# A change to a kernel

A Trainium2 kernel in Tile. Each change is traced through the code before it is run; then its result is given, and at the end why.

## The kernel

This version passes the check below.

~~~python
from contextlib import ExitStack
import concourse.bass as bass
import concourse.tile as tile
from concourse import mybir
from concourse.masks import make_identity
from concourse._compat import with_exitstack
F32 = mybir.dt.float32
I32 = mybir.dt.int32
AF = mybir.ActivationFunctionType
ALU = mybir.AluOpType
AX = mybir.AxisListType
P = 128
GROUPS = 32
EPS = 1e-5
HEADS0, D0 = 4, 64
HEADS1, D1 = 8, 32
TB = 512
HALF = P // 2
DEN_MAX = 1e25
DEN_MIN = 1e-20
class Later:
    def __init__(self):
        self.queue = []
    def after(self, steps, fn):
        self.queue.append([steps, fn])
    def tick(self):
        due = []
        for q in self.queue:
            q[0] -= 1
        due = [q for q in self.queue if q[0] <= 0]
        self.queue = [q for q in self.queue if q[0] > 0]
        for _, fn in due:
            fn()
    def flush(self):
        while self.queue:
            self.tick()
@with_exitstack
def kernel_body(
    ctx: ExitStack,
    tc: tile.TileContext,
    x: bass.AP,
    w_proj: bass.AP,
    b_proj: bass.AP,
    w_out: bass.AP,
    b_out: bass.AP,
    gn1_w: bass.AP,
    gn1_b: bass.AP,
    gn2_w: bass.AP,
    gn2_b: bass.AP,
    qkv_wT: bass.AP,
    proj_wT: bass.AP,
    proj_b: bass.AP,
    phys_bias: bass.AP,
    mlp_w1T: bass.AP,
    mlp_b1: bass.AP,
    mlp_w2T: bass.AP,
    mlp_b2: bass.AP,
    out: bass.AP,
):
    nc = tc.nc
    B, C, S = x.shape
    HID = mlp_w1T.shape[1]
    CC = C // P
    SB = S // P
    NT = S // TB
    HC = HID // P
    GSZ = C // GROUPS
    const = ctx.enter_context(tc.tile_pool(name="const", bufs=1))
    wp = const.tile([P, CC, 3, HEADS0, D0], F32, name="wp")
    for t in (1, 0, 2):
        for cc in range(CC):
            (nc.gpsimd if cc else nc.scalar).dma_start(
                wp[:, cc, t],
                w_proj[cc * P : (cc + 1) * P, :].rearrange(
                    "p (h t d) -> p t h d", t=3, d=D0
                )[:, t],
            )
    bp = b_proj.rearrange("(g i t d) -> i t d g", i=2, t=3, d=D0)
    bqk = const.tile([P, 3, HEADS0 // 2], F32, name="bqk")
    for i in range(2):
        for t in range(3):
            nc.gpsimd.dma_start(bqk[i * D0 : (i + 1) * D0, t, :], bp[i, t])
    pb = const.tile([P, HEADS1], F32, name="pb")
    nc.gpsimd.dma_start(pb, phys_bias.partition_broadcast(P))
    def load_vec(v, n, name):
        t = const.tile([P, n], F32, name=name)
        nc.gpsimd.dma_start(t, v.rearrange("(c p) -> p c", p=P))
        return t
    bo = load_vec(b_out, CC, "bo")
    g1w = load_vec(gn1_w, CC, "g1w")
    g1b = load_vec(gn1_b, CC, "g1b")
    g2w = load_vec(gn2_w, CC, "g2w")
    g2b = load_vec(gn2_b, CC, "g2b")
    pjb = load_vec(proj_b, CC, "pjb")
    m1b = load_vec(mlp_b1, HC, "m1b")
    m2b = load_vec(mlp_b2, CC, "m2b")
    def load_mat(w, name):
        k, n = w.shape
        t = const.tile([P, k // P, n], F32, name=name)
        nc.scalar.dma_start(t, w.rearrange("(c p) n -> p c n", p=P))
        return t
    wo = load_mat(w_out, "wo")
    wq = load_mat(qkv_wT, "wq")
    wpj = load_mat(proj_wT, "wpj")
    w1 = load_mat(mlp_w1T, "w1")
    w2 = load_mat(mlp_w2T, "w2")
    ident = const.tile([P, P], F32, name="ident")
    make_identity(nc, ident)
    gind = const.tile([P, P // GSZ], F32, name="gind")
    nc.vector.tensor_reduce(
        gind, ident.rearrange("p (g j) -> p g j", j=GSZ), AX.X, ALU.add
    )
    gavg = const.tile([P, P // GSZ, GSZ], F32, name="gavg")
    nc.vector.tensor_scalar(
        gavg,
        gind.unsqueeze(2).to_broadcast([P, P // GSZ, GSZ]),
        1.0 / GSZ,
        None,
        ALU.mult,
    )
    gavg = gavg.rearrange("p g j -> p (g j)")
    mhalf = const.tile([P, CC], F32, name="mhalf")
    nc.gpsimd.memset(mhalf, -0.5)
    ones = const.tile([P, D0], F32, name="ones")
    nc.gpsimd.memset(ones, 1.0)
    ebias = const.tile([P, HEADS1], F32, name="ebias")
    nc.scalar.activation(ebias, pb, AF.Exp)
    eones = const.tile([P, HEADS1, D1], F32, name="eones")
    nc.vector.tensor_copy(eones, ebias.unsqueeze(2).to_broadcast([P, HEADS1, D1]))
    bvo = const.tile([P, CC], F32, name="bvo")
    in_range = const.tile([P, 1], I32, name="in_range")
    with ExitStack() as first:
        first_pass(
            first, tc, x, out,
            dict(
                wp=wp, bqk=bqk, pb=pb, bo=bo, g1w=g1w, g1b=g1b, g2w=g2w,
                g2b=g2b, pjb=pjb, m1b=m1b, m2b=m2b, wo=wo, wq=wq, wpj=wpj, w1=w1,
                w2=w2, ident=ident, gavg=gavg, mhalf=mhalf, ones=ones, eones=eones,
                bvo=bvo,
                in_range=in_range,
            ),
        )
    good = nc.values_load(in_range[0:1, 0:1], min_val=0, max_val=1)
    with tc.If(good == 0):
        with ExitStack() as again:
            general_pass(
                again, tc, x, out,
                dict(
                    wp=wp, bqk=bqk, pb=pb, bo=bo, g1w=g1w, g1b=g1b, g2w=g2w,
                    g2b=g2b, pjb=pjb, m1b=m1b, m2b=m2b, wo=wo, wq=wq, wpj=wpj, w1=w1,
                    w2=w2, ident=ident, gavg=gavg, mhalf=mhalf, b_proj=b_proj,
                ),
            )
def first_pass(ctx, tc, x, out, k):
    nc = tc.nc
    B, C, S = x.shape
    CC, SB, NT = C // P, S // P, S // TB
    HC = k["w1"].shape[2] // P
    later = Later()
    act = ctx.enter_context(tc.tile_pool(name="act", bufs=1))
    work = ctx.enter_context(tc.tile_pool(name="work", bufs=2))
    small = ctx.enter_context(tc.tile_pool(name="small", bufs=2))
    ps_s = ctx.enter_context(
        tc.tile_pool(name="ps_s", bufs=1, space=bass.MemoryType.PSUM)
    )
    ps_a = ctx.enter_context(
        tc.tile_pool(name="ps_a", bufs=2, space=bass.MemoryType.PSUM)
    )
    turn, kept = [0], set()
    dram = ctx.enter_context(
        tc.tile_pool(name="dram", bufs=4, space=bass.MemoryType.DRAM)
    )
    def wide(name, n=None):
        while n is None:
            if turn[0] not in kept:
                n = turn[0]
            turn[0] = (turn[0] + 1) % 3
        return ps_s.tile([P, 2, TB], F32, tag=f"s{n}", name=name)
    def bank(name):
        return ps_a.tile([P, TB], F32, tag="acc", name=name)
    dsum, isum = (act.tile([P, 4 * TB // P], F32, name=n) for n in ("dsum", "isum"))
    for tot in (dsum, isum):
        nc.gpsimd.memset(tot, 0.0)
    def load_x(b):
        t = act.tile([P, CC, S], F32, tag="x", name=f"x_{b}", bufs=3)
        for cc in range(CC):
            nc.sync.dma_start(t[:, cc, :], x[b, cc * P : (cc + 1) * P, :])
        return t
    cols = [P]
    def product(o, w, r, **flags):
        for c0 in range(0, P, cols[0]):
            sl = slice(c0, c0 + cols[0])
            nc.tensor.matmul(o[sl], w[:, sl], r, **flags)
    def denominators(key, d, n, waits, then):
        w = 4 * TB // P
        spread = work.tile([P, w], F32, tag="spread", name=f"sp_{key}", bufs=2)
        row = dram.tile([4 * TB // n, n], F32, tag="row", name=f"row_{key}", bufs=4)
        full = work.tile([P, CC * TB], F32, tag="full", name=f"rd_{key}", bufs=1)[:, :n]
        nc.sync.dma_start(spread, d[::32].rearrange("p (a b) -> p a b", b=w))
        def invert():
            inverse = work.tile([P, w], F32, tag="inverse", name=f"inv_{key}", bufs=2)
            nc.vector.reciprocal(inverse, spread)
            nc.sync.dma_start(row.rearrange("r (a b) -> (r a) b", b=w), inverse)
            nc.gpsimd.tensor_add(dsum, dsum, spread)
            nc.gpsimd.tensor_add(isum, isum, inverse)
            num = P * n // (4 * TB)
            for r in range(P // num):
                nc.sync.dma_start(
                    full[r * num : (r + 1) * num], row[r].partition_broadcast(num)
                )
            later.after(waits[1], lambda: then(full))
        later.after(waits[0], invert)
    def den_copy(key, den):
        d = work.tile([P, TB], F32, tag="d", name=f"d_{key}", bufs=1)
        nc.scalar.copy(d, den)
        return d
    def attention_a(b, qT, kT, v, project):
        key, D, lag = f"a_{b}", D0, 2
        items = [(t, c) for t in range(NT) for c in range(CC)]
        units = [(i, kb) for i in range(len(items)) for kb in range(SB)]
        res = act.tile([P, CC, S], F32, tag="res", name=f"res_{key}")
        accs, held, sums = {}, {}, {}
        def scores(i, kb):
            t, c = items[i]
            s = wide(f"s_{key}_{i}_{kb}")
            for g in range(2):
                for h in range(0, P, HALF):
                    nc.tensor.matmul(
                        s[h : h + HALF, g, :],
                        kT[g * D : (g + 1) * D, c, kb * P + h : kb * P + h + HALF],
                        qT[g * D : (g + 1) * D, c, t * TB : (t + 1) * TB],
                        start=True,
                        stop=True,
                    )
            e = work.tile([P, 2, TB], F32, tag="e", name=f"e_{key}_{i}_{kb}", bufs=8)
            nc.scalar.activation(e, s, AF.Exp, scale=float(D) ** -0.5)
            return i, kb, e
        def weigh(i, kb, e):
            t, c = items[i]
            if kb == 0:
                if i % 2:
                    kept.add(2)
                    acc = wide(f"acc_{key}_{i}", 2)
                    accs[i] = [acc[:, h, :] for h in range(2)]
                else:
                    accs[i] = [bank(f"acc_{key}_{i}_{h}") for h in range(2)]
            for h in range(2):
                for g in range(2):
                    nc.tensor.matmul(
                        accs[i][h][g * D : (g + 1) * D, :],
                        v[h * HALF : (h + 1) * HALF, kb, c * 2 + g],
                        e[h * HALF : (h + 1) * HALF, g, :],
                        start=(kb == 0),
                        stop=(kb == SB - 1),
                    )
            if kb == 0:
                held[i] = e
                return
            if kb == 1:
                sums[i] = work.tile([P, 2, TB], F32, tag="es", name=f"es_{key}_{i}", bufs=4)
            nc.vector.tensor_add(sums[i], held[i] if kb == 1 else sums[i], e)
            if kb == SB - 1:
                r = res[:, c, t * TB : (t + 1) * TB]
                one, two = accs.pop(i)
                nc.scalar.copy(r, one)
                nc.vector.tensor_add(r, r, two)
                kept.discard(2)
                if c == CC - 1:
                    later.after(1, lambda: normalise(t))
        def normalise(t):
            half = TB // 2
            den = wide(f"den_{key}_{t}")[:, 0, :]
            for c in range(CC):
                for g in range(2):
                    for h in range(2):
                        j = (2 * g + h) * 32
                        nc.tensor.matmul(
                            den[j : j + 32, c * half : (c + 1) * half],
                            k["ones"][:, :32],
                            sums[t * CC + c][:, g, h * half : (h + 1) * half],
                            start=True,
                            stop=True,
                        )
            denominators(
                f"{key}_{t}", den_copy(f"{key}_{t}", den), CC * TB,
                (2, 5) if t < NT - 1 else (1, 1),
                lambda full: scale(t, full),
            )
        def scale(t, full):
            r = res[:, :, t * TB : (t + 1) * TB]
            halves = [
                y.rearrange(form, c=CC, h=2)
                for y, form in ((r, "p c (h q) -> p c h q"), (full, "p (h c q) -> p c h q"))
            ]
            nc.vector.tensor_mul(halves[0], *halves)
            later.after(1 if t < NT - 1 else 4, lambda: project(t, res))
        cols[0] = 32
        pending = []
        for n, u in enumerate(units):
            pending.append(scores(*u))
            if n >= lag:
                weigh(*pending.pop(0))
            yield
        for p in pending:
            weigh(*p)
            if p is pending[-1]:
                cols[0] = P
            yield
    def attention_b(b, qT, kT, v, project):
        key, D = f"b_{b}", D1
        G = P // D
        items = [(t, c) for c in range(CC) for t in range(NT)]
        units = [(i, kb) for i in range(len(items)) for kb in range(SB)]
        res = {}
        accs, held, sums = {}, {}, {}
        def scores(i, kb):
            t, c = items[i]
            tiles = [wide(f"s_{key}_{i}_{kb}_{n}") for n in range(G // 2)]
            for g in range(G):
                for h in range(0, P, HALF):
                    nc.tensor.matmul(
                        tiles[g // 2][h : h + HALF, g % 2, :],
                        kT[g * D : (g + 1) * D, c, kb * P + h : kb * P + h + HALF],
                        qT[g * D : (g + 1) * D, c, t * TB : (t + 1) * TB],
                        start=True,
                        stop=True,
                    )
            es = []
            for n, s in enumerate(tiles):
                e = work.tile(
                    [P, 2, TB], F32, tag="e", name=f"e_{key}_{i}_{kb}_{n}", bufs=8
                )
                nc.scalar.activation(e, s, AF.Exp, scale=float(D) ** -0.5)
                es.append(e)
            return i, kb, es
        def weigh(i, kb, es):
            t, c = items[i]
            if kb == 0:
                accs[i] = bank(f"acc_{key}_{i}")
            for g in range(G):
                nc.tensor.matmul(
                    accs[i][g * D : (g + 1) * D, :],
                    v[:, kb, c * G + g],
                    es[g // 2][:, g % 2, :],
                    start=(kb == 0),
                    stop=(kb == SB - 1),
                )
            if kb == 0:
                held[i] = es
                return
            if kb == 1:
                sums[i] = [
                    work.tile([P, 2, TB], F32, tag="es", name=f"es_{key}_{i}_{n}", bufs=4)
                    for n in range(G // 2)
                ]
            for n, e in enumerate(es):
                d = sums[i][n]
                nc.vector.tensor_add(d, held[i][n] if kb == 1 else d, e)
            if kb == SB - 1:
                if t not in res:
                    res[t] = act.tile(
                        [P, CC, TB], F32, tag="res1" if t else "res", name=f"res_{key}_{t}"
                    )
                r = res[t][:, c, :]
                nc.scalar.copy(r, accs.pop(i))
                last = i == len(items) - 1
                later.after(1 if last else 2, lambda: normalise(i, r, last))
        def normalise(i, r, last):
            t, c = items[i]
            den = bank(f"den_{key}_{i}")
            for g in range(G):
                nc.tensor.matmul(
                    den[g * D : (g + 1) * D, :],
                    k["eones"][:, c * G + g],
                    sums[i][g // 2][:, g % 2, :],
                    start=True,
                    stop=True,
                )
            denominators(
                f"{key}_{i}", den_copy(f"{key}_{i}", den), TB,
                ((3, 5) if b + 1 < B else (1, 1)) if last else (2, 2),
                lambda full: scale(i, r, last, full),
            )
        def scale(i, r, last, full):
            t, c = items[i]
            nc.vector.tensor_mul(r, r, full)
            if c == CC - 1:
                wait = (10 if b + 1 < B else 1) if last else 1
                later.after(wait, lambda: project(t, res[t]))
        cols[0] = D
        pending = None
        for u in units:
            now = scores(*u)
            if pending:
                weigh(*pending)
            pending = now
            yield
        weigh(*pending)
        yield
        cols[0] = P
    def out_proj(key, w, nk, src, bias, xs, t, stats):
        ps = wide(f"{key}_{t}")
        for co in range(CC):
            for kc in range(nk):
                product(
                    ps[:, co, :],
                    w[:, kc, co * P : (co + 1) * P],
                    src(kc),
                    start=(kc == 0),
                    stop=(kc == nk - 1),
                )
        for co in range(CC):
            y = xs[:, co, t * TB : (t + 1) * TB]
            nc.vector.scalar_tensor_tensor(
                y, ps[:, co, :], bias[:, co : co + 1], y, ALU.add, ALU.add
            )
            if stats is not None:
                nc.vector.bn_stats(stats[:, co, t, :], y)
    def group_norm(key, src, stats, gw, gb, tag, out_tile, wait):
        st = {}
        def averages(name, src):
            ps = wide(name)
            if cols[0] == P:
                product(ps[:, 0, :CC], k["gavg"], src, start=True, stop=True)
                return [(slice(0, P), ps[:, 0, :CC])]
            halves = [slice(h, h + HALF) for h in range(0, P, HALF)]
            for n, sl in enumerate(halves):
                nc.tensor.matmul(
                    ps[sl, n, :CC], k["gavg"][sl, sl], src[sl], start=True, stop=True
                )
            return [(sl, ps[sl, n, :CC]) for n, sl in enumerate(halves)]
        def means():
            mv = small.tile([P, CC, 2], F32, tag="mv", name=f"mv_{key}")
            for cc in range(CC):
                nc.vector.bn_aggr(mv[:, cc, :], stats[:, cc].rearrange("p t k -> p (t k)"))
            mean_c = small.tile([P, CC], F32, tag="mean_c", name=f"mean_c_{key}")
            nc.vector.tensor_copy(mean_c, mv[:, :, 0])
            st.update(mv=mv, mean_c=mean_c)
            later.after(wait, variances)
        def variances():
            mean = small.tile([P, CC], F32, tag="mean", name=f"mean_{key}")
            for sl, ps in averages(f"gm_{key}", st["mean_c"]):
                nc.vector.tensor_copy(mean[sl], ps)
            dv = small.tile([P, CC], F32, tag="dv", name=f"dv_{key}")
            nc.vector.tensor_sub(dv, st["mean_c"], mean)
            nc.vector.tensor_mul(dv, dv, dv)
            tv = small.tile([P, CC], F32, tag="tv", name=f"tv_{key}")
            nc.vector.tensor_add(tv, dv, st["mv"][:, :, 1])
            st.update(mean=mean, tv=tv)
            later.after(1 if cols[0] == P else 2, apply)
        def apply():
            rstd = small.tile([P, CC], F32, tag="rstd", name=f"rstd_{key}")
            for sl, ps in averages(f"gv_{key}", st["tv"]):
                nc.vector.tensor_scalar(rstd[sl], ps, EPS, None, ALU.add)
            nc.gpsimd.tensor_tensor(rstd, rstd, k["mhalf"], ALU.pow)
            a = small.tile([P, CC], F32, tag="ga", name=f"ga_{key}")
            nc.vector.tensor_mul(a, rstd, gw)
            ma = small.tile([P, CC], F32, tag="gma", name=f"gma_{key}")
            nc.vector.tensor_mul(ma, st["mean"], a)
            c = small.tile([P, CC], F32, tag="gc", name=f"gc_{key}")
            nc.vector.tensor_sub(c, gb, ma)
            y = act.tile([P, CC, S], F32, tag=tag, name=f"gn_{key}")
            out_tile.append(y)
            for t in range(NT):
                sl = slice(t * TB, (t + 1) * TB)
                for cc in range(CC):
                    nc.vector.tensor_scalar(
                        y[:, cc, sl], src[:, cc, sl],
                        a[:, cc : cc + 1], c[:, cc : cc + 1], ALU.mult, ALU.add,
                    )
        means()
    def qkv(key, D, src, weights, b_qk, v_scale, qT, kT, v_dst):
        def qk(ch, which, t):
            ps = wide(f"qk_{key}_{ch}_{which}_{t}")[:, 0]
            for cc in range(CC):
                product(
                    ps,
                    weights(cc, which)[:, ch * P : (ch + 1) * P],
                    src[:, cc, t * TB : (t + 1) * TB],
                    start=(cc == 0),
                    stop=(cc == CC - 1),
                )
            d = (kT if which else qT)[:, ch, t * TB : (t + 1) * TB]
            if b_qk is None:
                nc.scalar.copy(d, ps)
            else:
                nc.scalar.activation(
                    d, ps, AF.Identity, bias=b_qk[:, which, ch : ch + 1]
                )
        def v(n):
            ps = wide(f"v_{key}_{n}")[:, 0]
            for i in range(2):
                sb = 2 * n + i
                for cc in range(CC):
                    product(
                        ps[:, i * C : (i + 1) * C],
                        src[:, cc, sb * P : (sb + 1) * P],
                        weights(cc, 2),
                        start=(cc == 0),
                        stop=(cc == CC - 1),
                    )
            d = v_dst[:, 2 * n : 2 * n + 2]
            ps = ps.rearrange("p (b h d) -> p b h d", b=2, d=D)
            if v_scale is None:
                nc.scalar.copy(d, ps)
            else:
                nc.vector.tensor_mul(
                    d, ps, v_scale.unsqueeze(1).to_broadcast([P, 2, C // D, D])
                )
        return (
            [
                lambda ch=ch, which=which, t=t: qk(ch, which, t)
                for ch in range(CC) for which in (1, 0) for t in range(NT)
            ],
            [lambda n=n: v(n) for n in range(SB // 2)],
        )
    def qkv_0(b, xb):
        q = act.tile([P, CC, S], F32, tag="q0", name=f"q0_{b}")
        kk = act.tile([P, CC, S], F32, tag="k0", name=f"k0_{b}")
        v = act.tile([P, SB, HEADS0, D0], F32, tag="v0", name=f"v0_{b}")
        return (q, kk, v), qkv(
            f"a{b}", D0, xb,
            lambda cc, which: k["wp"][:, cc, which].rearrange("p h d -> p (h d)"),
            k["bqk"], None, q, kk, v,
        )
    def qkv_1(b, xn):
        q = act.tile([P, CC, S], F32, tag="q1", name=f"q1_{b}")
        kk = act.tile([P, CC, S], F32, tag="k1", name=f"k1_{b}")
        v = act.tile([P, SB, HEADS1, D1], F32, tag="v1", name=f"v1_{b}")
        return (q, kk, v), qkv(
            f"b{b}", D1, xn,
            lambda cc, which: k["wq"][:, cc, which * C : (which + 1) * C],
            None, k["eones"], q, kk, v,
        )
    def attention_0(b, qkv_tiles, xb, norm):
        q, kk, v = qkv_tiles
        stats = small.tile([P, CC, NT, 6], F32, tag="st0", name=f"st0_{b}", bufs=2)
        def project(t, res):
            out_proj(
                f"o{b}", k["wo"], CC,
                lambda kc: res[:, kc, t * TB : (t + 1) * TB],
                k["bvo"], xb, t, stats,
            )
            if t == NT - 1:
                norm(stats)
        return attention_a(b, q, kk, v, project)
    def attention_1(b, qkv_tiles, xb, norm):
        q, kk, v = qkv_tiles
        stats = small.tile([P, CC, NT, 6], F32, tag="st1", name=f"st1_{b}", bufs=2)
        def project(t, res):
            out_proj(
                f"j{b}", k["wpj"], CC,
                lambda kc: res[:, kc, :],
                k["pjb"], xb, t, stats,
            )
            if t == NT - 1:
                norm(stats)
        return attention_b(b, q, kk, v, project)
    def mlp(b, xb, hn):
        gs = {}
        def hidden(t, hc):
            ps = wide(f"m1_{b}_{t}_{hc}")[:, 0, :]
            for cc in range(CC):
                nc.tensor.matmul(
                    ps,
                    k["w1"][:, cc, hc * P : (hc + 1) * P],
                    hn[0][:, cc, t * TB : (t + 1) * TB],
                    start=(cc == 0),
                    stop=(cc == CC - 1),
                )
            g = work.tile([P, TB], F32, tag="g", name=f"g_{b}_{t}_{hc}", bufs=16)
            nc.scalar.activation(g, ps, AF.Gelu, bias=k["m1b"][:, hc : hc + 1])
            gs[t, hc] = g
        def reduce(t, co, half):
            n = TB // 2
            ps = wide(f"m2_{b}_{t}_{co}_{half}")[:, 0, :n]
            for hc in range(HC):
                product(
                    ps,
                    k["w2"][:, hc, co * P : (co + 1) * P],
                    gs[t, hc][:, half * n : (half + 1) * n],
                    start=(hc == 0),
                    stop=(hc == HC - 1),
                )
            y = xb[:, co, t * TB + half * n : t * TB + (half + 1) * n]
            nc.vector.scalar_tensor_tensor(
                y, ps, k["m2b"][:, co : co + 1], y, ALU.add, ALU.add
            )
            if half:
                nc.sync.dma_start(
                    out[b, co * P : (co + 1) * P, t * TB : (t + 1) * TB],
                    xb[:, co, t * TB : (t + 1) * TB],
                )
        return (
            [lambda t=t, hc=hc: hidden(t, hc) for t in range(NT) for hc in range(HC)],
            [
                lambda t=t, co=co, half=half: reduce(t, co, half)
                for t in range(NT) for co in range(CC) for half in range(2)
            ],
        )
    def run(stage, fill=None):
        for n, _ in enumerate(stage):
            later.tick()
            if fill and n in fill:
                fill[n]()
    def run_pieces(pieces):
        for piece in pieces:
            piece()
            later.tick()
    xs = {0: load_x(0)}
    tiles0, (first_qk, first_v) = qkv_0(0, xs[0])
    run_pieces(first_qk + first_v)
    def fold_bias():
        ps = wide("bvo")[:, 0, :]
        for co in range(CC):
            for kc in range(CC):
                nc.tensor.matmul(
                    ps[:, co : co + 1],
                    k["wo"][:, kc, co * P : (co + 1) * P],
                    k["bqk"][:, 2, kc : kc + 1],
                    start=(kc == 0),
                    stop=(kc == CC - 1),
                )
        nc.vector.tensor_add(k["bvo"], ps[:, :CC], k["bo"])
    later.after(2, fold_bias)
    hidden, outputs = [], []
    last = NT * CC * SB - 1
    for b in range(B):
        if b + 1 < B:
            xs[b + 1] = load_x(b + 1)
        xn = []
        run(
            attention_0(
                b, tiles0, xs[b],
                lambda st, b=b, xn=xn: group_norm(
                    f"g{b}", xs[b], st, k["g1w"], k["g1b"], "res", xn, 3
                ),
            )
        )
        first = []
        if b + 1 < B:
            tiles0, (first_qk, first_v) = qkv_0(b + 1, xs[b + 1])
            first = first_qk + first_v
        run_pieces(first if b == 0 else hidden)
        later.flush()
        tiles1, (qk, v) = qkv_1(b, xn[0])
        n = len(qk) // CC
        run_pieces(qk[:n] + v)
        fill = dict(zip((0, 1, 2, 4), qk[n:]))
        rest = outputs + (first if b > 0 else [])
        end = []
        if b == B - 1:
            rest, end = rest[:4], rest[4:]
        for m, piece in enumerate(rest):
            fill[5 + m * (last - 5) // (len(rest) - 1)] = piece
        hn = []
        run(
            attention_1(
                b, tiles1, xs[b],
                lambda st, b=b, hn=hn: group_norm(
                    f"h{b}", xs[b], st, k["g2w"], k["g2b"], "q1", hn,
                    4 if b + 1 < B else 2,
                ),
            ),
            fill,
        )
        run_pieces(end)
        hidden, outputs = mlp(b, xs[b], hn)
    later.flush()
    run_pieces(hidden + outputs)
    ok = small.tile([P, 2], F32, name="ok", bufs=1)
    for j, (what, most) in enumerate(((dsum, DEN_MAX), (isum, 1.0 / DEN_MIN))):
        top = small.tile([P, 1], F32, tag="top", name=f"top_{j}")
        nc.vector.tensor_reduce(top, what, AX.X, ALU.add)
        nc.vector.tensor_scalar(ok[:, j : j + 1], top, most, None, ALU.is_le)
    both = small.tile([P, 1], F32, name="both", bufs=1)
    nc.vector.tensor_mul(both, ok[:, 0:1], ok[:, 1:2])
    row = bank("ok_row")
    nc.tensor.transpose(row[0:1, :P], both, k["ident"])
    least = small.tile([P, 1], F32, name="least", bufs=1)
    nc.vector.tensor_reduce(least[0:1], row[0:1, :P], AX.X, ALU.min)
    nc.vector.tensor_copy(k["in_range"][0:1], least[0:1])
def general_pass(ctx, tc, x, out, k):
    nc = tc.nc
    B, C, S = x.shape
    CC, SB, NT, QT = C // P, S // P, S // TB, TB // P
    HC = k["w1"].shape[2] // P
    act = ctx.enter_context(tc.tile_pool(name="g_act", bufs=1))
    work = ctx.enter_context(tc.tile_pool(name="g_work", bufs=2))
    small = ctx.enter_context(tc.tile_pool(name="g_small", bufs=2))
    ps_s = ctx.enter_context(
        tc.tile_pool(name="g_ps_s", bufs=2, space=bass.MemoryType.PSUM)
    )
    ps_m = ctx.enter_context(
        tc.tile_pool(name="g_ps_m", bufs=4, space=bass.MemoryType.PSUM)
    )
    bv = small.tile([P, HEADS0, D0], F32, name="bv", bufs=1)
    nc.gpsimd.dma_start(
        bv,
        k["b_proj"].rearrange("(h t d) -> t h d", t=3, d=D0)[2].partition_broadcast(P),
    )
    pbs = small.tile([P, HEADS1], F32, name="pbs", bufs=1)
    nc.vector.tensor_scalar(pbs, k["pb"], float(D1) ** 0.5, None, ALU.mult)
    def mm_tile(name):
        return ps_m.tile([P, TB], F32, tag="mm", name=name)
    def attention(key, H, D, qA, kA, vA, scale, bias, resT):
        nb = H // qA.shape[1]
        per = P // D
        for t in range(NT):
            tb = slice(t * TB, (t + 1) * TB)
            for h in range(H):
                lo, sl = (h % nb) * 64, h // nb
                nm = small.tile([P, QT], F32, tag="nm", name=f"nm_{key}_{t}_{h}")
                for j in range(QT):
                    qb = t * QT + j
                    s = ps_s.tile([P, NT, TB], F32, tag="s", name=f"m_{key}_{t}_{h}_{j}")
                    for u in range(NT):
                        nc.tensor.matmul(
                            s[:, u, :],
                            qA[lo : lo + D, sl, qb * P : (qb + 1) * P],
                            kA[lo : lo + D, sl, u * TB : (u + 1) * TB],
                            start=True,
                            stop=True,
                        )
                    nc.vector.tensor_reduce(
                        nm[:, j : j + 1], s, AX.XY, ALU.max, negate=True
                    )
                row = mm_tile(f"row_{key}_{t}_{h}")
                for j in range(QT):
                    nc.tensor.transpose(
                        row[0:1, j * P : (j + 1) * P], nm[:, j : j + 1], k["ident"]
                    )
                d = qA[lo + D : lo + D + 1, sl, tb]
                if bias is None:
                    nc.vector.tensor_copy(d, row[0:1, :])
                else:
                    nc.vector.tensor_scalar(
                        d, row[0:1, :], pbs[0:1, h : h + 1], None, ALU.subtract
                    )
                acc = mm_tile(f"acc_{key}_{t}_{h}")
                for kb in range(SB):
                    s = ps_s.tile([P, NT, TB], F32, tag="s", name=f"w_{key}_{t}_{h}_{kb}")
                    nc.tensor.matmul(
                        s[:, 0, :],
                        kA[lo : lo + D + 1, sl, kb * P : (kb + 1) * P],
                        qA[lo : lo + D + 1, sl, tb],
                        start=True,
                        stop=True,
                    )
                    e = work.tile([P, TB], F32, tag="e", name=f"e_{key}_{t}_{h}_{kb}")
                    nc.scalar.activation(
                        e, s[:, 0, :], AF.Exp, scale=scale,
                        bias=0.0 if bias is None else bias[:, h : h + 1],
                    )
                    nc.tensor.matmul(
                        acc[: 2 * D, :],
                        vA[:, kb, h].rearrange("p o d -> p (o d)"),
                        e,
                        start=(kb == 0),
                        stop=(kb == SB - 1),
                    )
                rden = work.tile([P, TB], F32, tag="rden", name=f"rden_{key}_{t}_{h}")
                nc.vector.reciprocal(rden[:D, :], acc[D : 2 * D, :])
                r0 = (h % per) * D
                nc.vector.tensor_mul(
                    resT[r0 : r0 + D, h // per, tb], acc[:D, :], rden[:D, :]
                )
    def out_proj(key, w, nk, src, bias, xs, t, stats):
        for co in range(CC):
            ps = mm_tile(f"{key}_{t}_{co}")
            for kc in range(nk):
                nc.tensor.matmul(
                    ps,
                    w[:, kc, co * P : (co + 1) * P],
                    src(kc),
                    start=(kc == 0),
                    stop=(kc == nk - 1),
                )
            y = xs[:, co, t * TB : (t + 1) * TB]
            nc.vector.scalar_tensor_tensor(
                y, ps, bias[:, co : co + 1], y, ALU.add, ALU.add
            )
            if stats is not None:
                nc.vector.bn_stats(stats[:, co, t, :], y)
    def group_norm(key, src, stats, gw, gb):
        def tiny(name):
            return small.tile([P, CC], F32, tag=name, name=f"{name}_{key}")
        mv = small.tile([P, CC, 2], F32, tag="mv", name=f"mv_{key}")
        for cc in range(CC):
            nc.vector.bn_aggr(mv[:, cc, :], stats[:, cc].rearrange("p t k -> p (t k)"))
        mean_c, mean, dv, sq, tv = (tiny(n) for n in ("mean_c", "mean", "dv", "sq", "tv"))
        ve, rstd, a, ma, c = (tiny(n) for n in ("ve", "rstd", "a", "ma", "c"))
        nc.vector.tensor_copy(mean_c, mv[:, :, 0])
        ps = mm_tile(f"gm_{key}")
        nc.tensor.matmul(ps[:, :CC], k["gavg"], mean_c, start=True, stop=True)
        nc.vector.tensor_copy(mean, ps[:, :CC])
        nc.vector.tensor_sub(dv, mean_c, mean)
        nc.vector.tensor_mul(sq, dv, dv)
        nc.vector.tensor_add(tv, sq, mv[:, :, 1])
        ps2 = mm_tile(f"gv_{key}")
        nc.tensor.matmul(ps2[:, :CC], k["gavg"], tv, start=True, stop=True)
        nc.vector.tensor_scalar(ve, ps2[:, :CC], EPS, None, ALU.add)
        nc.gpsimd.tensor_tensor(rstd, ve, k["mhalf"], ALU.pow)
        nc.vector.tensor_mul(a, rstd, gw)
        nc.vector.tensor_mul(ma, mean, a)
        nc.vector.tensor_sub(c, gb, ma)
        y = act.tile([P, CC, S], F32, tag="gn", name=f"gn_{key}")
        for cc in range(CC):
            nc.vector.tensor_scalar(
                y[:, cc, :], src[:, cc, :],
                a[:, cc : cc + 1], c[:, cc : cc + 1], ALU.mult, ALU.add,
            )
        return y
    def qkv(key, H, D, src, weights, b_qk, b_v):
        nb, per = (1, 2) if D == 64 else (2, 4)
        qA = act.tile([P, H // nb, S], F32, tag="qA", name=f"qA_{key}")
        kA = act.tile([P, H // nb, S], F32, tag="kA", name=f"kA_{key}")
        vA = act.tile([P, SB, H, 2, D], F32, tag="vA", name=f"vA_{key}")
        for i in range(nb):
            nc.gpsimd.memset(kA[i * 64 + D : i * 64 + D + 1], 1.0)
        nc.gpsimd.memset(vA[:, :, :, 1, :], 1.0)
        for ch in range(CC):
            for which, dst in ((0, qA), (1, kA)):
                for t in range(NT):
                    ps = mm_tile(f"qk_{key}_{ch}_{which}_{t}")
                    for cc in range(CC):
                        nc.tensor.matmul(
                            ps,
                            weights(cc, which)[:, ch * P : (ch + 1) * P],
                            src[:, cc, t * TB : (t + 1) * TB],
                            start=(cc == 0),
                            stop=(cc == CC - 1),
                        )
                    for i in range(per):
                        h = ch * per + i
                        lo = (h % nb) * 64
                        d = dst[lo : lo + D, h // nb, t * TB : (t + 1) * TB]
                        p = ps[i * D : (i + 1) * D, :]
                        if b_qk is None:
                            nc.vector.tensor_copy(d, p)
                        else:
                            bias = b_qk[i * D : (i + 1) * D, which, ch : ch + 1]
                            nc.vector.tensor_scalar(d, p, bias, None, ALU.add)
        for sb in range(SB):
            ps = mm_tile(f"v_{key}_{sb}")
            for cc in range(CC):
                nc.tensor.matmul(
                    ps[:, :C],
                    src[:, cc, sb * P : (sb + 1) * P],
                    weights(cc, 2),
                    start=(cc == 0),
                    stop=(cc == CC - 1),
                )
            psv = ps[:, :C].rearrange("p (h d) -> p h d", d=D)
            if b_v is None:
                nc.vector.tensor_copy(vA[:, sb, :, 0, :], psv)
            else:
                nc.vector.tensor_tensor(vA[:, sb, :, 0, :], psv, b_v, ALU.add)
        return qA, kA, vA
    with tc.For_i(0, B, 1) as b:
        xb = act.tile([P, CC, S], F32, tag="x", name="gx")
        nc.sync.dma_start(
            xb, x[bass.ds(b, 1)].rearrange("o (c p) s -> p (o c) s", p=P)
        )
        res = act.tile([P, CC, S], F32, tag="res", name="gres")
        st = small.tile([P, CC, NT, 6], F32, tag="st", name="gst0")
        attention(
            "ga", HEADS0, D0,
            *qkv(
                "ga", HEADS0, D0, xb,
                lambda cc, which: k["wp"][:, cc, which].rearrange("p h d -> p (h d)"),
                k["bqk"], bv,
            ),
            float(D0) ** -0.5, None, res,
        )
        for t in range(NT):
            out_proj(
                "go", k["wo"], CC, lambda kc: res[:, kc, t * TB : (t + 1) * TB],
                k["bo"], xb, t, st,
            )
        xn = group_norm("gg", xb, st, k["g1w"], k["g1b"])
        res1 = act.tile([P, CC, S], F32, tag="res", name="gres1")
        st1 = small.tile([P, CC, NT, 6], F32, tag="st", name="gst1")
        attention(
            "gb", HEADS1, D1,
            *qkv(
                "gb", HEADS1, D1, xn,
                lambda cc, which: k["wq"][:, cc, which * C : (which + 1) * C],
                None, None,
            ),
            float(D1) ** -0.5, k["pb"], res1,
        )
        for t in range(NT):
            out_proj(
                "gj", k["wpj"], CC, lambda kc: res1[:, kc, t * TB : (t + 1) * TB],
                k["pjb"], xb, t, st1,
            )
        hn = group_norm("gh", xb, st1, k["g2w"], k["g2b"])
        for t in range(NT):
            g = act.tile([P, HC, TB], F32, tag="g", name=f"gg_{t}")
            for hc in range(HC):
                ps = mm_tile(f"gm1_{t}_{hc}")
                for cc in range(CC):
                    nc.tensor.matmul(
                        ps,
                        k["w1"][:, cc, hc * P : (hc + 1) * P],
                        hn[:, cc, t * TB : (t + 1) * TB],
                        start=(cc == 0),
                        stop=(cc == CC - 1),
                    )
                nc.scalar.activation(
                    g[:, hc, :], ps, AF.Gelu, bias=k["m1b"][:, hc : hc + 1]
                )
            out_proj("gm2", k["w2"], HC, lambda kc: g[:, kc, :], k["m2b"], xb, t, None)
        nc.sync.dma_start(
            out[bass.ds(b, 1)].rearrange("o (c p) s -> p (o c) s", p=P), xb
        )
def kernel(**inputs):
    import numpy as _np
    import concourse.bacc as _bacc
    import concourse.tile as _tile
    from concourse import mybir as _mybir
    from concourse.bass_utils import run_bass_kernel_spmd as _run
    x = _np.asarray(inputs["x"])
    B, C, H, W = x.shape
    given = {"x": x.reshape(B, C, H * W)}
    for name in (
        "L0_conv_w_proj", "L0_conv_b_proj", "L0_conv_w_out", "L0_conv_b_out",
        "L1_conv_gn1_w", "L1_conv_gn1_b", "L1_conv_gn2_w", "L1_conv_gn2_b",
        "L1_conv_qkv_w", "L1_conv_proj_w", "L1_conv_proj_b", "L1_conv_phys_bias",
        "L1_conv_mlp_w1", "L1_conv_mlp_b1", "L1_conv_mlp_w2", "L1_conv_mlp_b2",
    ):
        a = _np.asarray(inputs[name])
        if name in ("L1_conv_qkv_w", "L1_conv_proj_w", "L1_conv_mlp_w1", "L1_conv_mlp_w2"):
            a = a.T
        elif name == "L1_conv_phys_bias":
            a = a.reshape(-1)
        given[name] = a
    nc = _bacc.Bacc("TRN2", target_bir_lowering=False, num_devices=1)
    arrays, args = {}, []
    for name, a in given.items():
        a = _np.ascontiguousarray(a)
        arrays[f"in_{name}_dram"] = a
        args.append(nc.dram_tensor(f"in_{name}_dram", a.shape, _mybir.dt.from_np(a.dtype), kind="ExternalInput").ap())
    args.append(nc.dram_tensor("out_0_dram", (B, C, H * W), F32, kind="ExternalOutput").ap())
    with _tile.TileContext(nc) as tc:
        kernel_body(tc, *args)
    r = _run(nc, [arrays], core_ids=[0])
    return r.results[0]["out_0_dram"].reshape(B, C, H, W)
~~~

## The check

Each version is built for the chip and then run in the instruction-level simulator with its race detector on. The run must end, and the outputs must be finite and agree with the reference within bounds. A version can fail by a data race, a semaphore race, a deadlock, NaN or inf, wrong values, a read of memory that it has not written, or a refusal by the build. The simulator fills memory that was never written with NaN and refuses most reads of bytes that still belong to an earlier tile. Tile gives a tile its slot at its first write; tiles of one tag take their slots in the order in which the code first writes them, while other ready work may be reordered; a deadlock over slots is found when the kernel is built.

## Change 1, to the kernel above

~~~diff
--- before.py
+++ after.py
@@ -166,15 +166,17 @@
     ps_a = ctx.enter_context(
         tc.tile_pool(name="ps_a", bufs=2, space=bass.MemoryType.PSUM)
     )
-    turn, kept = [0], set()
     dram = ctx.enter_context(
         tc.tile_pool(name="dram", bufs=4, space=bass.MemoryType.DRAM)
     )
+    order, kept = [0, 1, 2], set()
+    def use(n):
+        order.remove(n)
+        order.append(n)
     def wide(name, n=None):
-        while n is None:
-            if turn[0] not in kept:
-                n = turn[0]
-            turn[0] = (turn[0] + 1) % 3
+        if n is None:
+            n = next(m for m in order if m not in kept)
+        use(n)
         return ps_s.tile([P, 2, TB], F32, tag=f"s{n}", name=name)
     def bank(name):
         return ps_a.tile([P, TB], F32, tag="acc", name=name)
@@ -222,6 +224,8 @@
         accs, held, sums = {}, {}, {}
         def scores(i, kb):
             t, c = items[i]
+            if kb == 0 and i % 2:
+                kept.add(2)
             s = wide(f"s_{key}_{i}_{kb}")
             for g in range(2):
                 for h in range(0, P, HALF):
@@ -239,7 +243,6 @@
             t, c = items[i]
             if kb == 0:
                 if i % 2:
-                    kept.add(2)
                     acc = wide(f"acc_{key}_{i}", 2)
                     accs[i] = [acc[:, h, :] for h in range(2)]
                 else:
@@ -283,7 +286,7 @@
                         )
             denominators(
                 f"{key}_{t}", den_copy(f"{key}_{t}", den), CC * TB,
-                (2, 5) if t < NT - 1 else (1, 1),
+                (2, 7) if t < NT - 1 else (1, 1),
                 lambda full: scale(t, full),
             )
         def scale(t, full):
@@ -298,12 +301,14 @@
         pending = []
         for n, u in enumerate(units):
             pending.append(scores(*u))
+            if n == len(units) - 1:
+                break
             if n >= lag:
                 weigh(*pending.pop(0))
             yield
-        for p in pending:
-            weigh(*p)
-            if p is pending[-1]:
+        while pending:
+            weigh(*pending.pop(0))
+            if not pending:
                 cols[0] = P
             yield
     def attention_b(b, qT, kT, v, project):
@@ -557,7 +562,7 @@
                 norm(stats)
         return attention_b(b, q, kk, v, project)
     def mlp(b, xb, hn):
-        gs = {}
+        gs, held, slot = {}, [], []
         def hidden(t, hc):
             ps = wide(f"m1_{b}_{t}_{hc}")[:, 0, :]
             for cc in range(CC):
@@ -571,10 +576,17 @@
             g = work.tile([P, TB], F32, tag="g", name=f"g_{b}_{t}_{hc}", bufs=16)
             nc.scalar.activation(g, ps, AF.Gelu, bias=k["m1b"][:, hc : hc + 1])
             gs[t, hc] = g
-        def reduce(t, co, half):
+        def reduce(t, co, half, part):
             n = TB // 2
-            ps = wide(f"m2_{b}_{t}_{co}_{half}")[:, 0, :n]
-            for hc in range(HC):
+            if part == 0:
+                held.append(wide(f"m2_{b}_{t}_{co}_{half}")[:, 0, :n])
+                kept.add(order[-1])
+                slot.append(order[-1])
+            else:
+                use(slot[-1])
+                kept.discard(slot.pop())
+            ps = held[-1]
+            for hc in range(part * HC // 2, (part + 1) * HC // 2):
                 product(
                     ps,
                     k["w2"][:, hc, co * P : (co + 1) * P],
@@ -582,6 +594,8 @@
                     start=(hc == 0),
                     stop=(hc == HC - 1),
                 )
+            if part == 0:
+                return
             y = xb[:, co, t * TB + half * n : t * TB + (half + 1) * n]
             nc.vector.scalar_tensor_tensor(
                 y, ps, k["m2b"][:, co : co + 1], y, ALU.add, ALU.add
@@ -594,19 +608,24 @@
         return (
             [lambda t=t, hc=hc: hidden(t, hc) for t in range(NT) for hc in range(HC)],
             [
-                lambda t=t, co=co, half=half: reduce(t, co, half)
+                lambda t=t, co=co, half=half, part=part: reduce(t, co, half, part)
                 for t in range(NT) for co in range(CC) for half in range(2)
+                for part in range(2)
             ],
         )
     def run(stage, fill=None):
         for n, _ in enumerate(stage):
+            pieces = fill.get(n, ()) if fill else ()
+            if n > last:
+                run_pieces(pieces, False)
             later.tick()
-            if fill and n in fill:
-                fill[n]()
-    def run_pieces(pieces):
+            if n <= last:
+                run_pieces(pieces, False)
+    def run_pieces(pieces, tick=True):
         for piece in pieces:
             piece()
-            later.tick()
+            if tick:
+                later.tick()
     xs = {0: load_x(0)}
     tiles0, (first_qk, first_v) = qkv_0(0, xs[0])
     run_pieces(first_qk + first_v)
@@ -645,14 +664,16 @@
         later.flush()
         tiles1, (qk, v) = qkv_1(b, xn[0])
         n = len(qk) // CC
-        run_pieces(qk[:n] + v)
-        fill = dict(zip((0, 1, 2, 4), qk[n:]))
+        run_pieces(qk[:n] + v[:1])
+        own = [v[1], qk[n], v[2], qk[n + 1], v[3], *qk[n + 2 :]]
+        fill = {m: [piece] for m, piece in enumerate(own)}
         rest = outputs + (first if b > 0 else [])
         end = []
         if b == B - 1:
-            rest, end = rest[:4], rest[4:]
+            rest, end = rest[:8], rest[8:]
         for m, piece in enumerate(rest):
-            fill[5 + m * (last - 5) // (len(rest) - 1)] = piece
+            at = len(own) + m * (last + 1 - len(own)) // max(1, len(rest) - 1)
+            fill.setdefault(at, []).append(piece)
         hn = []
         run(
             attention_1(
~~~

### Trace

1. The diff, hunk by hunk.
 - `wide`: the `turn` counter becomes a list `order` with `use(n)`; tags s0, s1 and s2 are unchanged, each one slot of two PSUM banks.
 - `attention_a.scores`: gains `if kb == 0 and i % 2: kept.add(2)`.
 - `attention_a.weigh`: loses its `kept.add(2)`.
 - `normalise`: the wait (2, 5) becomes (2, 7).
 - The `attention_a` tail: a `break` on the last unit, then a `while pending` drain.
 - `mlp.reduce`: split into two parts over hc, with `held`, `slot` and `kept`; an open accumulation stays in an s tile between parts.
 - `run`/`run_pieces`: fill entries become lists, and steps past `last` run their pieces before the tick.
 - Main loop: of `v` only `v[:1]` is made ahead; `own` and `rest` are spread over the fill steps.

2. Sizes. HEADS0*D0 = 256 gives C = 256 and CC = 2. The new `v[3]` needs SB // 2 >= 4, and the tags "res"/"res1" fit NT = 2, so S = 1024, SB = 8, `last` = 31. There are 4 items of 8 units in each attention. ps_s holds 3 tags at two banks each (6 banks) and ps_a holds 2 banks, so all 8 banks are taken, matching the Trainium skill's PSUM page, which gives 8 banks of 2 KiB per partition. No spare slot exists for any s tag.

3. `order` itself. `n = next(m for m in order if m not in kept)` followed by `use(n)` moves n to the end; with nothing kept this is plain rotation 0, 1, 2. The explicit `wide(name, 2)` also goes through `use`. `next` would fail only with all three kept. The list operations close; what matters is the contents of `kept`.

4. Does moving `kept.add(2)` into `scores` keep slot 2 reserved for the odd item's accumulator? In the loop, step n calls `scores(*u)` for unit n and, with `lag` 2, weighs unit n-2. For i = 1, unit 8 is (1, 0).
 - n = 8: `scores(1, 0)` puts 2 into `kept`; then `weigh(0, 6)`.
 - n = 9: `scores(1, 1)`; then `weigh(0, 7)`, where kb == SB - 1. That block runs `kept.discard(2)` with no condition on i. So 2 leaves `kept`, though item 0 used `bank` tiles.
 - n = 10: `scores(1, 2)` runs with `kept` empty; then `weigh(1, 0)` runs `acc = wide(f"acc_{key}_{i}", 2)`. No line adds 2 back, because the old `kept.add(2)` just before it is removed.
 The accumulator is therefore placed in tag s2 while s2 is not kept.

5. Is s2 actually chosen again before the accumulator is finished? For b = 0, `run_pieces(first_qk + first_v)` makes 8 + 4 = 12 calls, leaving order [0, 1, 2]. Step 0 takes 0. Step 1 takes 1, and its tick fires `fold_bias`, taking 2. Steps 2 to 7 take 0, 1, 2, 0, 1, 2. Step 8 takes 0 (2 kept), giving [1, 2, 0]. Step 9 takes 1, giving [2, 0, 1], then the discard. Step 10: scores take 2, giving [0, 1, 2]; the accumulator is then `wide(.., 2)`, leaving [0, 1, 2]. Step 11 takes 0 and step 12 takes 1, giving [2, 0, 1]. Step 13, `scores(1, 5)`, takes 2.
 No other `wide` call intervenes: item 0 has c = 0, so `normalise` is not queued at its end.

6. What step 13 means. The tile `s_a_0_1_5` has tag s2, one slot, first written after `acc_a_0_1`. Its first matmul needs the accumulator's slot released. The accumulator's last accessors are the copy and add in `weigh(1, 7)`, after all matmuls of that item, up to step 17. Among those, `weigh(1, 5)` reads `e` of unit (1, 5), which is the `activation` output of `s_a_0_1_5`. So the score tile waits for the release, the release waits for `weigh(1, 5)`, and that waits for the score tile. Reordering ready work cannot break this, since each edge is a data or slot edge. It is a deadlock over slots on every schedule.

7. Could the earlier form have had the same hole? There `kept.add(2)` came in `weigh(1, 0)`, one step after the discard by `weigh(0, 7)`, so 2 stayed kept from step 10 to `weigh(1, 7)`. The order of add and discard is exactly what the change reverses.

8. The tail and `normalise`. At the last unit the `break` leaves `scores(31)` without its own weigh or yield; the drain then weighs units 29, 30 and 31, one yield each. All units are weighed once, and yields n = 31, 32, 33 still exist. The 7-tick wait applies to t = 0 only; queued after item 1 at step 17, it completes within the stage. No fault here.

9. `reduce` in parts. With HC = 8 the halves are hc 0..3 and 4..7; `start` is only at hc 0 and `stop` only at 7. The PSUM page says a matmul without the first flag adds where the bit is set, so the sum carries across the gap if the bank is not reused. `kept.add(order[-1])` names the slot just taken; the next part discards it. `attention_b.scores` needs two wide tiles, and two remain. The parts alternate strictly, and `rest[:8]` ends on a part 1, at 7 + 7*25//7 = 32, which the final yield runs. This closes.

10. The fill of v and qk. v[1] runs after step 0 and is first read by `weigh` kb 2 at step 3; v[2] after step 2, read at step 5; v[3] after step 4, read at step 7. The c = 1 qk pieces end at step 6, read from unit 16. For b = 0 `rest` is empty, and `max(1, ...)` is not even reached. Every write precedes its read.

11. Weighing. The split accumulations and refill order hold. The reservation of slot 2 is lost in the very first `attention_a`, at step 9, and step 13 then closes a wait cycle, met when the kernel is scheduled, before any data can be wrong. The forecast is a deadlock over the s2 slot found at build.

Verdict before the run: it deadlocks (chance of passing: 3 in 100).

### Result

The version deadlocked.

~~~text
DeadlockException: Deadlock detected!
Tile x_3_3591 (needed by I-3592, InstDMACopy from kernel.py::189) is waiting for a slot of tag 'x' of pool 'act' (bufs=3); all of that tag's slots are held by x_0_140, x_1_202, x_2_1641.
Tile s_a_0_1_5_364 (needed by I-365, InstMatmult from kernel.py::232) is waiting for a slot of tag 's2' of pool 'ps_s' (bufs=1); all of that tag's slots are held by acc_a_0_1_334.
Tile s_a_0_2_1_412 (needed by I-413, InstMatmult from kernel.py::232) is waiting for a slot of tag 's0' of pool 'ps_s' (bufs=1); all of that tag's slots are held by s_a_0_1_6_376.
Tile den_a_0_0_426 (needed by I-427, InstMatmult from kernel.py::280) is waiting for a slot of tag 's1' of pool 'ps_s' (bufs=1); all of that tag's slots are held by s_a_0_1_7_388.
If the tiles on a line above must be live at the same time, raise bufs= for their tag or give some of them another tag.
  line 967, in kernel: with _tile.TileContext(nc) as tc:
~~~

## Trying a fix

Steps 4 to 6 found it: `s_a_0_1_5` waiting on 's2', held by `acc_a_0_1`, is step 13's score tile behind item 1's accumulator. The unconditional `kept.discard(2)` in `weigh(0, 7)` must run only for odd items; that preserves the early reservation.

~~~diff
--- before.py
+++ after.py
@@ -268,5 +268,6 @@
                 nc.scalar.copy(r, one)
                 nc.vector.tensor_add(r, r, two)
-                kept.discard(2)
+                if i % 2:
+                    kept.discard(2)
                 if c == CC - 1:
                     later.after(1, lambda: normalise(t))
~~~

Slot 2 now stays reserved from unit 8 to `weigh(1, 7)` and from unit 24 to `weigh(3, 7)`, so scores and `out_proj` rotate over s0 and s1. Both odd items release it, leaving `kept` empty for the next stage. No tile is added. The remaining risk is a second fault in the split `reduce` or the moved fill pieces, which the build deadlock hid; their counts and orders appear to close. Chance of passing: 91 in 100.

The patched version passed the check.

The pass confirms that limiting the discard to odd items removes the wait cycle in the build and that no second fault shows in the check; the patched version was not run on a chip. The patch cures the fault and gives up no part of the change: the early reservation in `scores` stays. The wait of 7 ticks, the split `reduce` and the moved pieces passed together, so no one of them is proven alone.

## Why change 1 failed

The deciding rule is that a tag with `bufs=1` gives its slot to the next tile only after the last accessor of the tile that holds it. It rests on the code's pools and on the message.

On a chip. The build stops while the instructions are being ordered, so no program exists and nothing reaches a chip.

The trace in hindsight. The cause was right. Steps 4 to 6 decided it and hold. A recount of the slot order gives the same numbers up to step 13, and carries on: steps 14, 15, 16 and 17 take 0, 1, 2 and 0, and the `normalise` after step 17 takes 1, which agrees with the other PSUM lines of the message. Step 2's shapes and step 9's HC = 8 are inferred, since the shapes are not printed; tile names up to `s_a_0_1_7`, followed by item 2, support SB = 8. The trace named no second fault. In the failing version the Python lines of steps 8 to 10 did issue their instructions, as `x_3_3591` in the message shows, but the build stopped before any of those instructions could run; the patched version keeps them and passes.

To carry over. When a reservation such as `kept.add(2)` moves earlier in a software pipeline with a lag, list every discard that can run between its new place and its owner's last use, including those made by the previous item.
